# A change to a kernel

A Trainium2 kernel in raw Bass. Each change is traced through the code before it is run; then its result is given, and at the end why.

## The inputs

From the reference program:

~~~python
kernel_name = 'mk_gnn_ffn_d1_gnn_r8_a0ba56'
_drawn_inputs = setup_inputs
def setup_inputs(seed: int=0):
    np.random.seed(seed)
    _w = jnp.asarray
    def _rec_inputs():
        import jax
        import jax.numpy as jnp
        _gk = jax.random.key(seed)
        x = -6.415e-05 + 1 * jax.random.normal(jax.random.fold_in(_gk, 1), (1250, 512), jnp.float32)
        _s = jax.random.randint(jax.random.fold_in(_gk, 2), (10000,), 0, 1250, jnp.int32)
        _d = jax.random.randint(jax.random.fold_in(_gk, 3), (10000,), 0, 1250, jnp.int32)
        _loop = jnp.arange(1250, dtype=jnp.int32)
        src = jnp.concatenate([_s, _d, _loop])
        dst = jnp.concatenate([_d, _s, _loop])
        _o = jnp.argsort(dst, stable=True)
        src = src[_o]
        dst = dst[_o]
        edge_attr_512 = -8.16379e-05 + 0.999858 * jax.random.normal(jax.random.fold_in(_gk, 12), (21250, 512), jnp.float32)
        return (x, src, dst, edge_attr_512)
    x, src, dst, edge_attr_512 = _rec_inputs()
    def _L0_gnn_setup():
        import jax, jax.numpy as jnp
        import numpy as np
        N_NODES = 2500
        N_EDGES = 25000
        N_SEG = 16
        EXTENT = 32
        N_PATHS = 64
        OP_SIZE = N_SEG * EXTENT
        key = jax.random.key(seed)
        k1, k2, k3, k4, k5, k6 = jax.random.split(key, 6)
        x_nodes = jax.random.normal(k1, (N_NODES, OP_SIZE), dtype=jnp.float32)
        x_edges = jax.random.normal(k2, (N_EDGES, OP_SIZE), dtype=jnp.float32)
        path_coeffs = jax.random.normal(k3, (N_PATHS,), dtype=jnp.float32)
        src = jax.random.randint(k4, (N_EDGES,), 0, N_NODES, dtype=jnp.int64)
        dst = jax.random.randint(k5, (N_EDGES,), 0, N_NODES, dtype=jnp.int64)
        path_indices = jax.random.randint(k6, (N_PATHS, 3), 0, N_SEG, dtype=jnp.int64)
        return {'x_nodes': x_nodes, 'x_edges': x_edges, 'path_coeffs': path_coeffs, 'src': src, 'dst': dst, 'path_indices': path_indices}
    _L0_gnn_all = _L0_gnn_setup()
    _L0_gnn_in = {k: v for k, v in _L0_gnn_all.items() if k in ('path_coeffs', 'path_indices')}
    del _L0_gnn_all
    def _L0_ffn_setup():
        import jax, jax.numpy as jnp
        import numpy as np
        FP8_MAX = 448.0
        K, N = (512, 512)
        key = jax.random.key(seed)
        kx, kw = jax.random.split(key)
        x = jax.random.normal(kx, (8, 1024, K), dtype=jnp.float32)
        weight = jax.random.normal(kw, (K, N), dtype=jnp.float32) * 0.02
        return {'x': x, 'weight': weight}
    _L0_ffn_all = _L0_ffn_setup()
    _L0_ffn_in = {k: v for k, v in _L0_ffn_all.items() if k in ('weight',)}
    del _L0_ffn_all
    return {'x': x, 'src': src, 'dst': dst, 'edge_attr_512': edge_attr_512, 'L0_gnn_path_coeffs': _L0_gnn_in['path_coeffs'], 'L0_gnn_path_indices': _L0_gnn_in['path_indices'], 'L0_ffn_weight': _L0_ffn_in['weight']}
def setup_inputs(seed=0):
    import zlib
    import numpy as np
    out = dict(_drawn_inputs(seed))
    spreads = {}
    factors = {}
    for name, (base, spread) in spreads.items():
        noise = np.random.default_rng([zlib.crc32(name.encode()), seed]).standard_normal(out[name].shape)
        drawn = base * np.exp(spread * noise) if base else spread * noise
        out[name] = jnp.asarray(drawn.astype(out[name].dtype))
    for name, factor in factors.items():
        out[name] = (out[name] * factor).astype(out[name].dtype)
    return out
~~~

## The kernel

This version passes the check below. Parts that the changes do not touch are left out, as marked.

~~~python
import concourse.bass as bass
from concourse import mybir
from concourse.alu_op_type import AluOpType as ALU
from contextlib import ExitStack
NODES, EDGES, DIM, PATHS = 1250, 21250, 512, 64
SEGS, EXT = 16, 32
P = 128
QUARTERS, EIGHTH = 4, 8
QCOLS = SEGS * EIGHTH
WIN = 32
WIN_TILES, GROUP_TILES = 3, 12
GROUP_WINS = GROUP_TILES // WIN_TILES
FULL_TILES = EDGES // P
TAIL = EDGES - FULL_TILES * P
GROUPS = -(-(FULL_TILES + 1) // GROUP_TILES)
TILES = GROUPS * GROUP_TILES
WINS = TILES // WIN_TILES
PAIRS = GROUPS // 2
# ... lines 19 to 22 left out
AHEAD = 1
GEN_PASSES = -(-NODES // WIN)
TABLE_ROWS = NODES + WIN
NT = 10
LAST = NODES - (NT - 1) * P
HALF = NT // 2
# ... lines 29 to 38 stand in the diff
            ident_c, cols_c, elem_c, out):
    fp32, bf16, i32 = mybir.dt.float32, mybir.dt.bfloat16, mybir.dt.int32
    ACT = mybir.ActivationFunctionType
    AX = mybir.AxisListType.X
    ctx = ExitStack()
    with ctx:
        def sb(name, shape, dt=fp32):
            return ctx.enter_context(nc.sbuf_tensor(name, shape, dt))
        def pb(name, shape, dt=fp32):
            return ctx.enter_context(nc.psum_tensor(name, shape, dt))
        def sem(name):
            return ctx.enter_context(nc.semaphore(name))
        xn_dram = nc.dram_tensor("xn_dram", [NODES, DIM], fp32, kind="Internal").ap()
        table = nc.dram_tensor("sum_table", [QUARTERS, TABLE_ROWS, QCOLS], fp32, kind="Internal").ap()
        x1 = [sb(f"x1_{b}", [P, GROUP_TILES, DIM]) for b in range(2)]
        x2 = [sb(f"x2_{b}", [P, GROUP_TILES, DIM]) for b in range(2)]
# ... lines 55 to 57 left out
        sums = [sb(f"sums_{s}", [P, GROUP_WINS, CHUNK * EIGHTH]) for s in range(2)]
        sums_T = [sb(f"sums_T_{s}", [P, GROUP_WINS, P]) for s in range(2)]
        rows = [sb(f"rows_{b}", [P, GROUP_WINS, QCOLS]) for b in range(2)]
# ... lines 61 to 65 left out
        base_f = sb("base_f", [P, WINS])
        outside = sb("outside", [P, CHECKS])
# ... lines 68 to 70 left out
        row_near = sb("row_near", [1, WINS], i32)
        row_far_f = sb("row_far_f", [1, WINS])
        row_far = sb("row_far", [1, WINS], i32)
# ... lines 74 to 77 left out
        i3_sb = sb("i3_sb", [P, CHUNKS], i32)
        coef_sb = sb("coef_sb", [P, CHUNKS])
        i3_col = sb("i3_col", [P, CHUNKS])
        combine = sb("combine", [P, CHUNKS, QCOLS])
# ... lines 82 to 88 stand in the diff
        mv = sb("mv", [P, NT, 2])
        var_e = sb("var_e", [P, NT])
        std = sb("std", [P, NT])
        inv = sb("inv", [P, NT])
        quot = sb("quot", [P, NT])
        rstd = sb("rstd", [P, NT])
# ... lines 95 to 101 stand in the diff
        scale = sb("scale", [P, 2])
        scale_inv = sb("scale_inv", [P, 2])
        out_scale = sb("out_scale", [P, 1])
        nodes0 = prod[0][:, :, :, :].rearrange("p t q e -> p (t q e)")[:, 0:NT * DIM]\
            .rearrange("p (t c) -> p t c", c=DIM)
        normed0 = prod[1][:, :, :, :].rearrange("p t q e -> p (t q e)")[:, 0:NT * DIM]\
            .rearrange("p (t c) -> p t c", c=DIM)
        w_sb, w_tmp, w_exp = (sb(name, [P, QUARTERS, DIM])[:, :, :] for name in ("w_sb", "w_tmp", "w_exp"))
        nodes1 = x1[0][:, 0:NT, :]
        y = x2[0][:, 0:NT, :]
        expo = x2[1][:, 0:NT, :]
        yq = prod[0][:, :, :, :].rearrange("p t q e -> p (t q e)")[:, 0:NT * DIM // 2]\
            .bitcast(bf16).rearrange("p (t c) -> p t c", c=DIM)
        yqT = prod[0][:, :, :, :].rearrange("p t q e -> p (t q e)")[:, NT * DIM // 2:NT * DIM]\
            .bitcast(bf16).rearrange("p (t k c) -> p t k c", k=4, c=P)
        res = normed0
        acc = [pb(f"acc_{s}", [P, GROUP_WINS, CHUNK * EIGHTH]) for s in range(2)]
        turn = [pb(f"turn_{s}", [P, GROUP_WINS, P]) for s in range(2)]
# ... lines 120 to 126 stand in the diff
        s_dst = sem("s_dst")
        s_src_in = sem("s_src_in")
        s_paths = sem("s_paths")
        s_weight = sem("s_weight")
        s_init = sem("s_init")
        s_dve = sem("s_dve")
# ... lines 133 to 135 left out
        s_normed_out = sem("s_normed_out")
# ... lines 137 to 144 left out
        s_zero = sem("s_zero")
        s_x1 = [sem(f"s_x1_{b}") for b in range(2)]
        s_x2 = [sem(f"s_x2_{b}") for b in range(2)]
# ... lines 148 to 155 left out
        s_rows = [sem(f"s_rows_{b}") for b in range(2)]
        s_added = [sem(f"s_added_{b}") for b in range(2)]
        s_rows_free = [sem(f"s_rows_free_{b}") for b in range(2)]
        s_far = sem("s_far")
# ... lines 160 to 167 stand in the diff
        s_mx1 = sem("s_mx1")
        s_mxb = sem("s_mxb")
        s_norm = sem("s_norm")
        s_y = sem("s_y")
# ... lines 172 to 175 left out
        s_yq = sem("s_yq")
        s_yT = sem("s_yT")
        s_yTc = sem("s_yTc")
        s_mm = sem("s_mm")
# ... lines 180 to 186 stand in the diff
                near()
# ... lines 188 to 193 stand in the diff
            sp.dma_start(dst_sb[:, :], dst_t).then_inc(s_dst, 16)
            for i, (t0, t1) in enumerate(X_CUTS):
                full = min(t1, NT - 1)
                sp.dma_start(nodes0[:, t0:full, :],
# ... lines 198 to 203 stand in the diff
                             edges[bass.ds(row, MAIN_TILES * P), :].rearrange("(t p) c -> p t c", p=P))\
                    .then_inc(s_x2[b], 16)
                if not tail:
                    sp.dma_start(x2[b][:, MAIN_TILES:GROUP_TILES, :],
                                 edges[bass.ds(row + MAIN_TILES * P, 2 * P), :]
                                 .rearrange("(t p) c -> p t c", p=P)).then_inc(s_x2[b], 16)
                else:
                    sp.dma_start(x2[b][:, MAIN_TILES:GROUP_TILES, :],
                                 edges[EDGES - P:EDGES, :].rearrange("(o p) c -> p o c", o=1)
# ... lines 213 to 219 stand in the diff
                    for b in range(2):
                        sp.wait_ge(s_prod[1], AHEAD + (n * PAIRS + it) * CHUNKS + (2 * b - 2))
                        load(2 * it + b, b)
                with sp.Fori(1, PAIRS - 1) as it:
                    step(it)
                for b in range(2):
                    sp.wait_ge(s_prod[1], AHEAD + (n * PAIRS + PAIRS - 1) * CHUNKS + (2 * b - 2))
                    load(GROUPS - 2 + b, b, tail=(b == 1))
            def far(p):
                edge_pass(p)
                sp.wait_ge(s_rows_free[1], AHEAD + (p + 1) * PAIRS)
                sp.sem_inc(s_waited_sp, 1)
            def near():
                edge_pass(0)
                sp.wait_ge(s_prod[1], AHEAD + (PAIRS - 1) * CHUNKS + CHUNKS // 2)
                sp.wait_ge(s_rows_free[0], AHEAD + PAIRS)
                sp.wait_ge(s_rows_free[1], AHEAD + PAIRS - 1)
            sp.wait_ge(s_flag, 1)
# ... lines 238 to 248 stand in the diff
                sp.dma_start(out[t * P:t * P + n, :], res[0:n, t, :]).then_inc(s_out, 16)
            sp.wait_ge(s_out, 16 * NT)
        @block.gpsimd
        def _(pool):
            def take_wait():
                pool.sem_inc(s_waited_pool, 1)
            def indices(g, b):
                nc.gpsimd.tensor_copy(src_slot[b][:, :], src_sb[:, bass.ds(g * GROUP_TILES, GROUP_TILES)])\
                    .then_inc(s_src, 1)
            def gather(n, it, b):
                pool.wait_ge(s_src, (n * PAIRS + it) * 2 + (b + 1))
                take_wait()
                for t in range(GROUP_TILES):
                    nc.gpsimd.indirect_dma_start(
# ... lines 263 to 285 stand in the diff
                with pool.Fori(1, PAIRS) as it:
                    for b in range(2):
                        k = n * PAIRS + it
                        pool.wait_ge(s_prod[1], AHEAD + k * CHUNKS + (2 * b - 2))
# ... lines 290 to 298 stand in the diff
            nc.gpsimd.memset(row_far_f[:, :], 0.0).then_inc(s_far, 1)
            pool.wait_ge(s_far, 1)
            nc.gpsimd.tensor_copy(row_far[:, :], row_far_f[:, :]).then_inc(s_far, 1)
            pool.wait_ge(s_src_in, 16)
            pool.wait_ge(s_flag, 1)
            pool.wait_ge(s_far, 2)
# ... lines 305 to 314 stand in the diff
                pool.wait_ge(s_far, p * 3 + 4)
                take_wait()
# ... lines 317 to 323 stand in the diff
            def link(ins):
                chain[0] += 1
                ins.then_inc(s_dve, 1)
                dve.wait_ge(s_dve, chain[0])
            def layer_stats(nodes, t0, t1, landed=()):
                tiles = range(t0, t1)
                first = chain[0]
                for t in tiles:
                    if t in landed:
                        dve.wait_ge(*landed[t])
                    chain[0] += 1
                    nc.vector.bn_stats(stats[:, t, :], nodes[:, t, :]).then_inc(s_dve, 1)
                for i, t in enumerate(tiles):
                    dve.wait_ge(s_dve, first + i + 1)
                    chain[0] += 1
                    nc.vector.bn_aggr(mv[:, t, :], stats[:, t, :]).then_inc(s_dve, 1)
                dve.wait_ge(s_dve, chain[0])
                nc.vector.tensor_scalar(var_e[:, t0:t1], mv[:, t0:t1, 1], 1e-5, None, ALU.add).then_inc(s_var, 1)
            def rstd_of(t0, t1, k):
                cs = slice(t0, t1)
                dve.wait_ge(s_std, k)
                link(nc.vector.reciprocal(inv[:, cs], std[:, cs]))
                link(nc.vector.tensor_tensor(quot[:, cs], var_e[:, cs], inv[:, cs], ALU.mult))
                link(nc.vector.tensor_tensor(quot[:, cs], quot[:, cs], std[:, cs], ALU.add))
                link(nc.vector.tensor_scalar(quot[:, cs], quot[:, cs], 0.5, None, ALU.mult))
                link(nc.vector.reciprocal(rstd[:, cs], quot[:, cs]))
# ... lines 350 to 354 left out
            def weight_to_fp8():
# ... lines 356 to 361 left out
                nc.vector.tensor_tensor(wq[:, :, :], w_tmp, w_exp, ALU.subtract).then_inc(s_wmax, 1)
            for s in range(2):
                dve.sem_inc(s_prod[s], AHEAD)
            nc.vector.memset(nodes0[96:P, NT - 1, :], 0.0).then_inc(s_zrow, 1)
            link(nc.vector.memset(ones[:, :], 1.0))
# ... lines 367 to 369 left out
            link(nc.vector.tensor_tensor(rel_near[:, :].rearrange("p (w t) -> p w t", t=WIN_TILES),
                                         dst_f[:, :].rearrange("p (w t) -> p w t", t=WIN_TILES),
                                         small[:, 0:WINS].rearrange("p (w o) -> p w o", o=1)
                                         .broadcast_to((P, WINS, WIN_TILES)), ALU.subtract))
            nc.vector.tensor_copy(row_near[:, :], small[0:1, 0:WINS])
            link(nc.vector.tensor_copy(base_f[:, :], small[:, 0:WINS]))
# ... lines 376 to 387 stand in the diff
            landed = {t0: (s_nodes[i], 16 if i < len(X_CUTS) - 1 else 32) for i, (t0, _) in enumerate(X_CUTS)}
            for h in range(2):
                layer_stats(nodes0, h * HALF, (h + 1) * HALF, landed)
                rstd_of(h * HALF, (h + 1) * HALF, h + 1)
                for t in range(h * HALF, (h + 1) * HALF):
                    last = nc.vector.tensor_scalar(normed0[:, t, :], nodes0[:, t, :], mv[:, t, 0:1],
                                                   rstd[:, t:t + 1], ALU.subtract, ALU.mult)
                last.then_inc(s_normed, 1)
            dve.wait_ge(s_const, 16 * 3)
            link(nc.vector.tensor_copy(rel_far[:, :], dst_f[:, :]))
            for rel in (rel_near, rel_far):
                nc.vector.memset(rel[:, FULL_TILES + 1:TILES], -1e5)
                link(nc.vector.tensor_tensor(rel[:, FULL_TILES:FULL_TILES + 1], rel[:, FULL_TILES:FULL_TILES + 1],
                                             elem[:, 1:2], ALU.add))
            dve.wait_ge(s_paths, 16 * 3)
            nc.vector.tensor_scalar(off_a[:, :], paths_sb[:, :, 0], float(EXT), None, ALU.mult)
            link(nc.vector.tensor_scalar(packed_f[:, :], paths_sb[:, :, 1], float(EXT * 65536), None, ALU.mult))
            link(nc.vector.tensor_tensor(packed_f[:, :], packed_f[:, :], off_a[:, :], ALU.add))
            link(nc.vector.tensor_copy(packed[:, :], packed_f[:, :]))
            link(nc.vector.tensor_scalar(i3_col[:, :], i3_sb[:, :], float(EIGHTH), elem[:, 0:1], ALU.mult, ALU.add))
            for c in range(CHUNKS):
# ... lines 409 to 414 stand in the diff
                                    apply_absolute_value=True).then_inc(s_wmax, 1)
            dve.wait_ge(s_mxT, 1)
            nc.vector.reduce_max(mx_all[:, 1:2], small[0:1, 128:256], AX).then_inc(s_mx1, 1)
# ... lines 418 to 420 left out
            regs = [dve.alloc_register(f"path_{p}") for p in range(PATHS // 2)]
            ra, rb = dve.alloc_register("off_a"), dve.alloc_register("off_b")
            def windows(rel, g, b):
                nc.vector.tensor_tensor(
                    onehot[b][:, :, :],
                    rel[:, bass.ds(g * GROUP_TILES, GROUP_TILES)].rearrange("p (t o) -> p t o", o=1)
                    .broadcast_to((P, GROUP_TILES, WIN)),
                    cols[:, 0:WIN].rearrange("p (o n) -> p o n", o=1).broadcast_to((P, GROUP_TILES, WIN)),
                    ALU.is_equal).then_inc(s_onehot[b], 1)
# ... lines 430 to 432 left out
            def edge_pass(n, rel):
                with dve.Fori(0, PAIRS) as it:
                    k = n * PAIRS + it
                    for b in range(2):
                        load_paths(0)
                        dve.wait_ge(s_x1[b], k * (16 * GROUP_TILES) + 16 * GROUP_TILES)
                        dve.wait_ge(s_x2[b], k * 32 + 32)
                        for c in range(CHUNKS):
                            s = c % 2
                            dve.wait_ge(s_scattered[s], AHEAD + k * CHUNKS + (2 * b + c // 2))
                            if c == 0:
                                windows(rel, 2 * it + b, b)
                            for q in range(CHUNK):
                                r = regs[(c % 2) * CHUNK + q]
                                dve.reg_alu(ra, r, 0xFFFF, ALU.bitwise_and)
                                dve.reg_alu(rb, r, 16, ALU.logical_shift_right)
                                a = dve.snap(ra, min_val=0, max_val=DIM - EXT)
                                bb = dve.snap(rb, min_val=0, max_val=DIM - EXT)
                                last = nc.vector.tensor_tensor(prod[s][:, :, q, :], x1[b][:, :, bass.ds(a, EXT)],
                                                               x2[b][:, :, bass.ds(bb, EXT)], ALU.mult)
                            last.then_inc(s_prod[s], 1)
                            if c == 1:
                                load_paths(2)
            def far(p):
                dve.wait_ge(s_far, p * 3 + 2)
# ... lines 458 to 474 stand in the diff
            nc.vector.reduce_max(mx_all[:, 0:1], small[0:1, 128:256], AX).then_inc(s_mx1, 1)
            dve.wait_ge(s_mxb, 2)
            fp8_scale(0)
# ... lines 478 to 508 stand in the diff
            act.dma_start(src_sb[:, :], src_t).then_inc(s_src_in, 16)
            act.dma_start(ident[:, :], ident_c).then_inc(s_const, 16)
            act.dma_start(cols[:, :], cols_c).then_inc(s_const, 16)
            act.dma_start(elem[:, :], elem_c).then_inc(s_const, 16)
# ... lines 513 to 515 left out
            def roots(k, t0, t1):
                act.wait_ge(s_var, k)
                cs = slice(t0, t1)
                nc.scalar.activation(std[:, cs], var_e[:, cs], ACT.Sqrt).then_inc(s_std, 1)
            roots(1, 0, HALF)
            act.wait_ge(s_normed, 1)
            act.dma_start(xn_dram[0:HALF * P, :].rearrange("(t p) c -> p t c", p=P),
                          normed0[:, 0:HALF, :]).then_inc(s_normed_out, 16)
# ... lines 524 to 526 left out
            act.dma_start(xn_dram[HALF * P:(NT - 1) * P, :].rearrange("(t p) c -> p t c", p=P),
                          normed0[:, HALF:NT - 1, :]).then_inc(s_normed_out, 16)
            act.dma_start(xn_dram[(NT - 1) * P:NODES, :], normed0[0:LAST, NT - 1, :]).then_inc(s_normed_out, 16)
            act.wait_ge(s_zero, 1)
            act.wait_ge(s_x1[0], 16 * GROUP_TILES)
            for q in range(QUARTERS):
                act.dma_start(table[q, NODES:TABLE_ROWS, :], zeros[0:WIN, :]).then_inc(s_table_init, 16)
            act.dma_start(table[:, 0:NODES, :], x_quarters).then_inc(s_table_init, 16)
            act.wait_ge(s_flag, 1)
            for ahead in (*s_sums, *s_sums_T, *s_rows):
                act.sem_inc(ahead, AHEAD)
            def edge_pass(n):
                with act.Fori(0, PAIRS) as it:
                    k = n * PAIRS + it
                    for c in range(BODY_CHUNKS + 1):
                        s = c % 2
                        if c >= 1:
                            act.wait_ge(s_turned[1 - s], k * CHUNKS + ((c - 1) // 2 + 1))
                            nc.scalar.activation(sums_T[1 - s][:, :, :], turn[1 - s][:, :, :], ACT.Copy)\
                                .then_inc(s_sums_T[1 - s], 1)
                        if c < BODY_CHUNKS:
                            act.wait_ge(s_scattered[s], AHEAD + k * CHUNKS + (c // 2 + 1))
                            nc.scalar.activation(sums[s][:, :, :], acc[s][:, :, :], ACT.Copy).then_inc(s_sums[s], 1)
                        if c in (CHUNKS, 2 * CHUNKS):
                            b = c // CHUNKS - 1
                            act.wait_ge(s_combined[b], k + 1)
# ... lines 553 to 584 stand in the diff
                pe.sem_inc(s_scattered[s], AHEAD)
            pe.wait_ge(s_dstf, 1)
            nc.tensor.matmul(small[:, 0:WINS], ones[0:1, :], dst_f[0:1, 0:TILES:WIN_TILES], start=True, stop=True)\
                .then_inc(s_base, 1)
# ... lines 589 to 602 left out
            def scatter(k, b, c):
# ... lines 604 to 606 left out
                pe.wait_ge(s_prod[s], AHEAD + k * CHUNKS + (2 * b + c // 2 + 1))
                pe.wait_ge(s_sums[s], AHEAD + k * CHUNKS + (2 * b + c // 2))
                for t in range(GROUP_TILES):
                    for q in range(QUARTERS):
                        last = nc.tensor.matmul(acc[s][32 * q:32 * q + 32, t // WIN_TILES, :], onehot[b][:, t, :],
                                                prod[s][:, t, :, EIGHTH * q:EIGHTH * q + EIGHTH],
                                                start=(t == 0), stop=(t == GROUP_TILES - 1),
                                                skip_group_check=True)
                last.then_inc(s_scattered[s], 1)
            def turn_chunk(k, c):
                s = c % 2
                pe.wait_ge(s_sums[s], AHEAD + k * CHUNKS + (c // 2 + 1))
                pe.wait_ge(s_sums_T[s], AHEAD + k * CHUNKS + c // 2)
                for w in range(GROUP_WINS):
                    last = nc.tensor.transpose(turn[s][:, w, :], sums[s][:, w, :], ident[:, :])
                last.then_inc(s_turned[s], 1)
            def combine_chunk(k, c):
                s, b, cc = c % 2, c // CHUNKS, c % CHUNKS
                pe.wait_ge(s_sums_T[s], AHEAD + k * CHUNKS + (c // 2 + 1))
                if cc == 0:
                    pe.wait_ge(s_rows[b], AHEAD + k)
                for w in range(GROUP_WINS):
                    last = nc.tensor.matmul(comb[b][:, w, :], sums_T[s][:, w, :], combine[:, cc, :],
                                            start=(cc == 0 and w == 0), stop=(cc == CHUNKS - 1),
                                            skip_group_check=True)
                if cc == CHUNKS - 1:
                    last.then_inc(s_combined[b], 1)
            def edge_pass(n):
                with pe.Fori(0, PAIRS) as it:
                    k = n * PAIRS + it
                    for c in range(BODY_CHUNKS + 1):
                        if c >= 1:
                            turn_chunk(k, c - 1)
                        if c < BODY_CHUNKS:
# ... lines 641 to 661 stand in the diff
                            last = nc.tensor.matmul(ffn_out[t % 4], yqT[:, t, q, :], wq[:, q, :],
                                                    start=(q == 0), stop=(q == QUARTERS - 1))
                        last.then_inc(s_mm, 1)
def kernel(x, src, dst, edge_attr_512, L0_gnn_path_coeffs, L0_gnn_path_indices, L0_ffn_weight):
    import numpy as np
    import concourse.bacc as bacc
    from concourse.bass_utils import run_bass_kernel_spmd
# ... lines 669 to 675 stand in the diff
        "edges": edges,
        "src_t": src[order].reshape(TILES, P).T,
        "dst_t": dst[order].reshape(TILES, P).T,
        "paths": paths,
        "i3_rep": np.repeat(paths[:, 2].reshape(CHUNKS, CHUNK), EIGHTH, 1).T,
        "coef_rep": np.repeat(coef.reshape(CHUNKS, CHUNK), EIGHTH, 1).T,
        "weight_q": weight.reshape(SEGS, QUARTERS, EIGHTH, SEGS, QUARTERS, EIGHTH).transpose(1, 0, 2, 4, 3, 5)
        .reshape(QUARTERS, P, DIM),
        "ident_c": np.eye(P, dtype=np.float32),
        "cols_c": np.tile(np.arange(P, dtype=np.float32), (P, 1)),
        "elem_c": elem.astype(np.float32),
# ... lines 687 to 696 left out
~~~

## The check

Each version is built for the chip and then run in the instruction-level simulator with its race detector on. The run must end, and the outputs must be finite and agree with the reference within bounds. A version can fail by a data race, a semaphore race, a deadlock, NaN or inf, wrong values, a read of memory that it has not written, or a refusal by the build. The simulator fills memory that was never written with NaN and refuses most reads of bytes that still belong to an earlier tile.

## Change 1, to the kernel above

~~~diff
--- before.py
+++ after.py
@@ -29,10 +29,11 @@
 X_CUTS = [(0, 3), (3, HALF), (HALF, 8), (8, NT)]
 EARLY = NT - 1
 LAST_WINS = WINS - GROUP_WINS
-ORDERED = WINS - 2
-CHECKS = TILES + ORDERED + GROUP_WINS
-PAIR = 2
-NPAIRS = NT // PAIR
+CHECKS = TILES + GROUP_WINS
+FIRST_TILES = 5
+UNITS = [(0, 1), (1, 3), (3, 5), (5, 7), (7, 9), (9, NT)]
+NU = len(UNITS)
+Y_BEFORE_ROOT = 4
 FP8_MAX = 448.0
 F32_ROUND = 1.5 * 2.0 ** 20
 def gnn_ffn(nc, x, x_quarters, edges, src_t, dst_t, paths, i3_rep, coef_rep, weight_q,
@@ -82,7 +83,9 @@
         ident = sb("ident", [P, P])
         ident_b = sb("ident_b", [P, P], bf16)
         cols = sb("cols", [P, P])
-        elem = sb("elem", [P, 2])
+        elem = sb("elem", [P, 3])
+        last_at = sb("last_at", [P, GROUP_WINS])
+        place = sb("place", [P, GROUP_WINS, P])
         ones = sb("ones", [P, P])
         zeros = sb("zeros", [P, QCOLS])
         stats = sb("stats", [P, NT, 6])
@@ -95,7 +98,7 @@
         wq = sb("wq", [P, QUARTERS, DIM], bf16)
         mx = sb("mx", [P, 2])
         mx_tile = sb("mx_tile", [P, NT])
-        shift = sb("shift", [P, NT])
+        shift = sb("shift", [P, EARLY])
         mx_all = sb("mx_all", [1, 2])
         mx_bc = sb("mx_bc", [P, 2])
         mx_inv = sb("mx_inv", [P, 2])
@@ -120,7 +123,8 @@
         comb = [pb(f"comb_{b}", [P, GROUP_WINS, QCOLS]) for b in range(2)]
         small = pb("small", [P, 512])
         turn_b = [turn[s][:, :, :].rearrange("p w c -> p (w c)").bitcast(bf16)
-                  .rearrange("p (t q c) -> p t q c", t=PAIR, q=QUARTERS) for s in range(2)]
+                  .rearrange("p (t q c) -> p t q c", t=2, q=QUARTERS) for s in range(2)]
+        last_sums = comb[0][:, :, :].rearrange("p w c -> p (w c)")
         ffn_out = [t[:, :, :].rearrange("p a b -> p (a b)") for t in (*comb, *acc)]
         s_const = sem("s_const")
         s_nodes = [sem(f"s_nodes_{i}") for i in range(len(X_CUTS))]
@@ -160,8 +164,9 @@
         s_waited_pool = sem("s_waited_pool")
         s_waited_dve = sem("s_waited_dve")
         s_waited_sp = sem("s_waited_sp")
-        s_table_done = sem("s_table_done")
-        s_back = [sem(f"s_back_{h}") for h in range(2)]
+        s_place = sem("s_place")
+        s_placed = sem("s_placed")
+        s_back = sem("s_back")
         s_zrow = sem("s_zrow")
         s_wmax = sem("s_wmax")
         s_mxT = sem("s_mxT")
@@ -180,7 +185,7 @@
         s_res = sem("s_res")
         s_out = sem("s_out")
         block = ctx.enter_context(nc.Block())
-        def branch_on(eng, near, far):
+        def branch_on(eng, near, far, far_end=None):
             flag = eng.alloc_register("flag")
             eng.load(flag, far_flag[0:1, 0:1])
             with eng.If_eq(flag, 0):
@@ -188,6 +193,8 @@
             with eng.Else():
                 with eng.Fori(0, GEN_PASSES) as p:
                     far(p)
+                if far_end is not None:
+                    far_end()
             eng.nop()
         @block.sync
         def _(sp):
@@ -198,6 +205,12 @@
                              x[t0 * P:full * P, :].rearrange("(t p) c -> p t c", p=P)).then_inc(s_nodes[i], 16)
             sp.wait_ge(s_zrow, 1)
             sp.dma_start(nodes0[0:LAST, NT - 1, :], x[(NT - 1) * P:NODES, :]).then_inc(s_nodes[-1], 16)
+            def load_first():
+                for t0, t1 in ((0, FIRST_TILES), (FIRST_TILES, GROUP_TILES)):
+                    if t0 > 0:
+                        sp.wait_ge(s_normed_out, 16 * 3)
+                    sp.dma_start(x2[0][:, t0:t1, :], edges[t0 * P:t1 * P, :].rearrange("(t p) c -> p t c", p=P))\
+                        .then_inc(s_x2[0], 16)
             def load(g, b, tail=False):
                 row = g * (GROUP_TILES * P)
                 sp.dma_start(x2[b][:, 0:MAIN_TILES, :],
@@ -213,7 +226,7 @@
                                  .broadcast_to((P, 2, DIM))).then_inc(s_x2[b], 16)
             def edge_pass(n):
                 sp.wait_ge(s_prod[1], n * (PAIRS * CHUNKS) + AHEAD)
-                load(0, 0)
+                load_first()
                 sp.wait_ge(s_x1[0], n * (16 * PAIRS * GROUP_TILES) + 16 * GROUP_TILES)
                 load(1, 1)
                 def step(it):
@@ -238,11 +251,9 @@
             branch_on(sp, near, far)
             for q in range(QUARTERS):
                 sp.dma_start(nodes1[:, 0:EARLY, q * QCOLS:(q + 1) * QCOLS],
-                             table[q, 0:EARLY * P, :].rearrange("(t p) c -> p t c", p=P)).then_inc(s_back[0], 16)
-            sp.wait_ge(s_table_done, 1)
-            sp.wait_ge(s_zrow, 2)
+                             table[q, 0:EARLY * P, :].rearrange("(t p) c -> p t c", p=P)).then_inc(s_back, 16)
             sp.dma_start(nodes1[0:LAST, NT - 1, :].rearrange("p (q c) -> p q c", q=QUARTERS),
-                         table[:, EARLY * P:NODES, :].rearrange("q p c -> p q c")).then_inc(s_back[1], 16)
+                         table[:, EARLY * P:NODES, :].rearrange("q p c -> p q c")).then_inc(s_back, 16)
             for t in range(NT):
                 sp.wait_ge(s_res, t + 1)
                 n = P if t < NT - 1 else LAST
@@ -263,23 +274,20 @@
                         out=x1[b][:, t, :], out_offset=None, in_=xn_dram,
                         in_offset=bass.IndirectOffsetOnAxis(ap=src_slot[b][:, t:t + 1], axis=0))\
                         .then_inc(s_x1[b], 16)
-            def add_rows(n, it, b, row_of, regs, steps):
+            def add_rows(n, it, b, row_of, regs):
                 pool.load(regs, row_of[0:1, bass.ds((2 * it + b) * GROUP_WINS, GROUP_WINS)])
                 k = n * PAIRS + it
                 pool.wait_ge(s_table_init, 16 * (1 + QUARTERS))
                 pool.wait_ge(s_rows[b], AHEAD + k + 1)
-                done = 0
-                for step in steps:
-                    for w in step:
-                        row = pool.snap(regs[w], min_val=0, max_val=TABLE_ROWS - WIN)
-                        pool.dma_start(table[:, bass.ds(row, WIN), :], rows[b][:, w, :], accum_op=ALU.add)\
-                            .then_inc(s_added[b], 16)
-                    done += len(step)
-                    pool.wait_ge(s_added[b], k * (16 * GROUP_WINS) + 16 * done)
-                    if done < GROUP_WINS:
+                for w in range(GROUP_WINS):
+                    row = pool.snap(regs[w], min_val=0, max_val=TABLE_ROWS - WIN)
+                    pool.dma_start(table[:, bass.ds(row, WIN), :], rows[b][:, w, :], accum_op=ALU.add)\
+                        .then_inc(s_added[b], 16)
+                    pool.wait_ge(s_added[b], k * (16 * GROUP_WINS) + 16 * (w + 1))
+                    if w < GROUP_WINS - 1:
                         take_wait()
                 pool.sem_inc(s_rows_free[b], 1)
-            def edge_pass(n, row_of, regs, steps):
+            def edge_pass(n, row_of, regs, last_slots):
                 for b in range(2):
                     indices(b, b)
                     gather(n, 0, b)
@@ -290,9 +298,9 @@
                         take_wait()
                         indices(2 * it + b, b)
                         gather(n, it, b)
-                        add_rows(n, it - 1, b, row_of, regs, steps)
-                for b in range(2):
-                    add_rows(n, PAIRS - 1, b, row_of, regs, steps)
+                        add_rows(n, it - 1, b, row_of, regs)
+                for b in last_slots:
+                    add_rows(n, PAIRS - 1, b, row_of, regs)
             for b in range(2):
                 pool.sem_inc(s_rows_free[b], AHEAD)
             nc.gpsimd.memset(zeros[:, :], 0.0).then_inc(s_zero, 1)
@@ -305,10 +313,10 @@
             pool.wait_ge(s_normed_out, 16 * 3)
             regs = [pool.alloc_register(f"row_{w}") for w in range(GROUP_WINS)]
             def near():
-                edge_pass(0, row_near, regs, steps=((0, 2), (1, 3)))
+                edge_pass(0, row_near, regs, last_slots=(0,))
             def far(p):
                 pool.wait_ge(s_ready, 1)
-                edge_pass(p, row_far, regs, steps=((0,), (1,), (2,), (3,)))
+                edge_pass(p, row_far, regs, last_slots=(0, 1))
                 nc.gpsimd.tensor_scalar(rel_far[:, :], rel_far[:, :], float(-WIN), None, ALU.add).then_inc(s_far, 1)
                 nc.gpsimd.tensor_scalar(row_far_f[:, :], row_far_f[:, :], float(WIN), None, ALU.add)\
                     .then_inc(s_far, 1)
@@ -317,7 +325,6 @@
                 nc.gpsimd.tensor_copy(row_far[:, :], row_far_f[:, :]).then_inc(s_far, 1)
                 pool.wait_ge(s_far, p * 3 + 5)
             branch_on(pool, near, far)
-            pool.nop().then_inc(s_table_done, 1)
         @block.vector
         def _(dve):
             chain = [0]
@@ -376,12 +383,8 @@
             nc.vector.tensor_scalar(outside[:, 0:TILES], rel_near[:, :], 0.0, None, ALU.is_lt)
             link(nc.vector.tensor_scalar(above[:, :], rel_near[:, :], float(WIN - 1), None, ALU.is_gt))
             nc.vector.tensor_tensor(outside[:, 0:TILES], outside[:, 0:TILES], above[:, :], ALU.add)
-            link(nc.vector.tensor_tensor(outside[:, TILES:TILES + ORDERED], base_f[:, 2:WINS], base_f[:, 0:ORDERED],
-                                         ALU.subtract))
-            nc.vector.tensor_scalar(outside[:, TILES:TILES + ORDERED], outside[:, TILES:TILES + ORDERED],
-                                    float(WIN), None, ALU.is_lt)
-            link(nc.vector.tensor_scalar(outside[:, TILES + ORDERED:CHECKS], base_f[:, LAST_WINS:WINS],
-                                         float(EARLY * P), None, ALU.is_lt))
+            link(nc.vector.tensor_scalar(outside[:, TILES:CHECKS], base_f[:, LAST_WINS:WINS], float(EARLY * P), None,
+                                         ALU.is_lt))
             nc.vector.reduce_sum(outside_n[:, :], outside[:, :], AX).then_inc(s_outside, 1)
             dve.wait_ge(s_outside_sum, 1)
             nc.vector.tensor_copy(far_flag[:, :], small[0:1, 64:65]).then_inc(s_flag, 1)
@@ -409,6 +412,11 @@
                 last = nc.vector.tensor_scalar(combine[:, c, :], cols[:, :], i3_col[:, c:c + 1], coef_sb[:, c:c + 1],
                                                ALU.is_equal, ALU.mult)
             last.then_inc(s_combine, 1)
+            link(nc.vector.tensor_scalar(last_at[:, :], base_f[:, LAST_WINS:WINS], elem[:, 2:3], None, ALU.add))
+            for w in range(GROUP_WINS):
+                last = nc.vector.tensor_scalar(place[:, w, :], cols[:, :], last_at[:, w:w + 1], None, ALU.is_equal)
+            last.then_inc(s_place, 1)
+            nc.vector.memset(mx_tile[:, :], 0.0)
             nc.vector.tensor_copy(ident_b[:, :], ident[:, :]).then_inc(s_ready, 1)
             dve.wait_ge(s_weight, 16)
             nc.vector.tensor_reduce(mx[:, 1:2], w_sb.rearrange("p a b -> p (a b)"), AX, ALU.max,
@@ -458,17 +466,26 @@
                 dve.sem_inc(s_waited_dve, 1)
                 edge_pass(p, rel_far)
             branch_on(dve, lambda: edge_pass(0, rel_near), far)
-            nc.vector.memset(nodes1[96:P, NT - 1, :], 0.0).then_inc(s_zrow, 1)
-            for h, (t0, t1) in enumerate(((0, EARLY), (EARLY, NT))):
-                layer_stats(nodes1, t0, t1, {t0: (s_back[h], 16 * QUARTERS if h == 0 else 16)})
-                rstd_of(t0, t1, 3 + h)
-                nc.vector.scalar_tensor_tensor(out=shift[:, t0:t1], in0=mv[:, t0:t1, 0], scalar=-1.0,
-                                               in1=rstd[:, t0:t1], op0=ALU.mult, op1=ALU.mult).then_inc(s_norm, 1)
-                for t in range(t0, t1):
-                    dve.wait_ge(s_y, t + 1)
-                    nc.vector.tensor_reduce(mx_tile[:, t:t + 1], y[:, t, :], AX, ALU.max,
-                                            apply_absolute_value=True).then_inc(s_dve, 1)
-                    chain[0] += 1
+            def row_max(t, n):
+                chain[0] += 1
+                nc.vector.tensor_reduce(mx_tile[0:n, t:t + 1], y[0:n, t, :], AX, ALU.max,
+                                        apply_absolute_value=True).then_inc(s_dve, 1)
+            dve.wait_ge(s_back, 16 * (QUARTERS + 1))
+            layer_stats(nodes1, 0, EARLY)
+            rstd_of(0, EARLY, 3)
+            nc.vector.scalar_tensor_tensor(out=shift[:, :], in0=mv[:, 0:EARLY, 0], scalar=-1.0,
+                                           in1=rstd[:, 0:EARLY], op0=ALU.mult, op1=ALU.mult).then_inc(s_norm, 1)
+            dve.wait_ge(s_placed, 1)
+            link(nc.vector.tensor_tensor(nodes1[0:LAST, NT - 1, :], nodes1[0:LAST, NT - 1, :], last_sums[0:LAST, :],
+                                         ALU.add))
+            layer_stats(nodes1, EARLY, NT)
+            rstd_of(EARLY, NT, 4)
+            link(nc.vector.tensor_scalar(y[:, NT - 1, :], nodes1[:, NT - 1, :], mv[:, NT - 1, 0:1],
+                                         rstd[:, NT - 1:NT], ALU.subtract, ALU.mult))
+            row_max(NT - 1, LAST)
+            for t in range(EARLY):
+                dve.wait_ge(s_y, t + 1)
+                row_max(t, P)
             dve.wait_ge(s_dve, chain[0])
             nc.vector.reduce_max(mx[:, 0:1], mx_tile[:, :], AX).then_inc(s_wmax, 1)
             dve.wait_ge(s_mxT, 2)
@@ -478,31 +495,31 @@
             nc.vector.scalar_tensor_tensor(out=out_scale[:, :], in0=scale_inv[:, 0:1], scalar=-1.0,
                                            in1=scale_inv[:, 1:2], op0=ALU.mult, op1=ALU.mult).then_inc(s_xscale, 1)
             def clip(i):
-                ts = slice(PAIR * i, PAIR * i + PAIR)
+                ts = slice(*UNITS[i])
                 dve.wait_ge(s_v, i + 1)
                 link(nc.vector.tensor_scalar(y[:, ts, :], y[:, ts, :], FP8_MAX, -FP8_MAX, ALU.min, ALU.max))
                 nc.vector.tensor_scalar(expo[:, ts, :].bitcast(i32), y[:, ts, :].bitcast(i32), 0x7F800000, None,
                                         ALU.bitwise_and).then_inc(s_expo, 1)
-            def round_pair(i):
-                ts = slice(PAIR * i, PAIR * i + PAIR)
+            def round_unit(i):
+                ts = slice(*UNITS[i])
                 dve.wait_ge(s_magic, i + 1)
                 link(nc.vector.scalar_tensor_tensor(out=y[:, ts, :], in0=expo[:, ts, :], scalar=F32_ROUND * 2.0 ** -6,
                                                     in1=y[:, ts, :], op0=ALU.max, op1=ALU.add))
                 nc.vector.scalar_tensor_tensor(out=yq[:, ts, :], in0=expo[:, ts, :], scalar=F32_ROUND * 2.0 ** -6,
                                                in1=y[:, ts, :], op0=ALU.max, op1=ALU.subtract).then_inc(s_yq, 1)
             def results(i):
-                for t in range(PAIR * i, PAIR * i + PAIR):
+                for t in range(*UNITS[i]):
                     dve.wait_ge(s_mm, t + 1)
                     nc.vector.scalar_tensor_tensor(out=res[:, t, :], in0=ffn_out[t % 4], scalar=out_scale[:, 0:1],
                                                    in1=nodes1[:, t, :], op0=ALU.mult, op1=ALU.add).then_inc(s_res, 1)
             clip(0)
-            for i in range(NPAIRS):
-                if i + 1 < NPAIRS:
+            for i in range(NU):
+                if i + 1 < NU:
                     clip(i + 1)
-                round_pair(i)
+                round_unit(i)
                 if i >= 2:
                     results(i - 2)
-            for i in range(NPAIRS - 2, NPAIRS):
+            for i in range(NU - 2, NU):
                 results(i)
         @block.scalar
         def _(act):
@@ -553,32 +570,35 @@
                             act.wait_ge(s_rows_free[b], AHEAD + k)
                             nc.scalar.activation(rows[b][:, :, :], comb[b][:, :, :], ACT.Copy).then_inc(s_rows[b], 1)
             branch_on(act, lambda: edge_pass(0), edge_pass)
-            for h, (t0, t1) in enumerate(((0, EARLY), (EARLY, NT))):
-                roots(3 + h, t0, t1)
-                act.wait_ge(s_norm, h + 1)
-                for t in range(t0, t1):
-                    nc.scalar.activation(y[:, t, :], nodes1[:, t, :], ACT.Identity, bias=shift[:, t:t + 1],
-                                         scale=rstd[:, t:t + 1]).then_inc(s_y, 1)
+            roots(3, 0, EARLY)
+            act.wait_ge(s_norm, 1)
+            for t in range(EARLY):
+                if t == Y_BEFORE_ROOT:
+                    roots(4, EARLY, NT)
+                nc.scalar.activation(y[:, t, :], nodes1[:, t, :], ACT.Identity, bias=shift[:, t:t + 1],
+                                     scale=rstd[:, t:t + 1]).then_inc(s_y, 1)
             def scaled(i):
-                ts = slice(PAIR * i, PAIR * i + PAIR)
+                ts = slice(*UNITS[i])
                 nc.scalar.activation(y[:, ts, :], y[:, ts, :], ACT.Copy, scale=scale[:, 0:1]).then_inc(s_v, 1)
             def magic(i):
-                ts = slice(PAIR * i, PAIR * i + PAIR)
+                ts = slice(*UNITS[i])
                 act.wait_ge(s_expo, i + 1)
                 nc.scalar.activation(expo[:, ts, :], expo[:, ts, :], ACT.Copy, scale=F32_ROUND).then_inc(s_magic, 1)
             def turned(i):
                 act.wait_ge(s_yT, i + 1)
-                nc.scalar.activation(yqT[:, PAIR * i:PAIR * i + PAIR, :, :], turn_b[i % 2], ACT.Copy).then_inc(s_yTc, 1)
+                t0, t1 = UNITS[i]
+                nc.scalar.activation(yqT[:, t0:t1, :, :], turn_b[i % 2][:, 0:t1 - t0, :, :], ACT.Copy)\
+                    .then_inc(s_yTc, 1)
             act.wait_ge(s_xscale, 1)
             scaled(0)
             scaled(1)
-            for i in range(NPAIRS):
+            for i in range(NU):
                 magic(i)
-                if i + 2 < NPAIRS:
+                if i + 2 < NU:
                     scaled(i + 2)
                 if i >= 1:
                     turned(i - 1)
-            turned(NPAIRS - 1)
+            turned(NU - 1)
         @block.tensor
         def _(pe):
             for s in range(2):
@@ -641,21 +661,40 @@
                             scatter(k, c // CHUNKS, c % CHUNKS)
                         if c >= 1:
                             combine_chunk(k, c - 1)
-            branch_on(pe, lambda: edge_pass(0), edge_pass)
+            def near():
+                edge_pass(0)
+                pe.wait_ge(s_rows[1], AHEAD + PAIRS)
+                pe.wait_ge(s_place, 1)
+                for q in range(QUARTERS):
+                    ps = slice(WIN * q, WIN * q + WIN)
+                    for w in range(GROUP_WINS):
+                        last = nc.tensor.matmul(last_sums[:, q * QCOLS:(q + 1) * QCOLS], place[ps, w, :],
+                                                rows[1][ps, w, :], start=(w == 0 and q == 0),
+                                                stop=(w == GROUP_WINS - 1), skip_group_check=True)
+                last.then_inc(s_placed, 1)
+            def far_end():
+                pe.wait_ge(s_zero, 1)
+                pe.wait_ge(s_rows[1], AHEAD + GEN_PASSES * PAIRS)
+                for q in range(QUARTERS):
+                    last = nc.tensor.matmul(last_sums[:, q * QCOLS:(q + 1) * QCOLS], zeros[:, :], zeros[:, :],
+                                            start=(q == 0), stop=True, skip_group_check=True)
+                last.then_inc(s_placed, 1)
+            branch_on(pe, near, edge_pass, far_end)
             spread_max(0, 3)
-            for i in range(NPAIRS + 1):
-                if i < NPAIRS:
+            for i in range(NU + 1):
+                if i < NU:
                     pe.wait_ge(s_yq, i + 1)
                     if i >= 2:
                         pe.wait_ge(s_yTc, i - 1)
-                    for h in range(PAIR):
+                    t0, t1 = UNITS[i]
+                    for t in range(t0, t1):
                         for q in range(QUARTERS):
-                            last = nc.tensor.transpose(turn_b[i % 2][:, h, q, :],
-                                                       yq[:, PAIR * i + h, q * P:(q + 1) * P], ident_b[:, :])
+                            last = nc.tensor.transpose(turn_b[i % 2][:, t - t0, q, :], yq[:, t, q * P:(q + 1) * P],
+                                                       ident_b[:, :])
                     last.then_inc(s_yT, 1)
                 if i >= 1:
                     pe.wait_ge(s_yTc, i)
-                    for t in range(PAIR * (i - 1), PAIR * i):
+                    for t in range(*UNITS[i - 1]):
                         if t >= 4:
                             pe.wait_ge(s_res, t - 3)
                         for q in range(QUARTERS):
@@ -669,7 +708,8 @@
     x, src, dst, edges, coef, paths, weight = (np.asarray(a) for a in (
         x, src, dst, edge_attr_512, L0_gnn_path_coeffs, L0_gnn_path_indices, L0_ffn_weight))
     order = np.concatenate([np.arange(FULL_TILES * P)] + [np.arange(EDGES - P, EDGES)] * 2)
-    elem = np.stack([np.arange(P) % EIGHTH, np.where(np.arange(P) < P - TAIL, -1e5, 0.0)], 1)
+    elem = np.stack([np.arange(P) % EIGHTH, np.where(np.arange(P) < P - TAIL, -1e5, 0.0),
+                     np.arange(P) % WIN - EARLY * P], 1)
     arrays = {
         "x": x,
         "x_quarters": x.reshape(NODES, SEGS, QUARTERS, EIGHTH).transpose(2, 0, 1, 3).reshape(QUARTERS, NODES, QCOLS),
~~~

### Trace

1. Diff hunks in order.
- Constants: `ORDERED` goes, `CHECKS` becomes `TILES + GROUP_WINS`; `FIRST_TILES`, `UNITS`, `NU`, `Y_BEFORE_ROOT` arrive.
- SBUF: `elem` gets a third column; `last_at`, `place` are new; `shift` shrinks to `EARLY` columns.
- PSUM: `last_sums` is a view of `comb[0]`, one bank.
- Semaphores: `s_table_done` goes; `s_place`, `s_placed` arrive; `s_back` becomes one.
- `branch_on` gains `far_end`.
- SP: `load_first` splits group 0 of `x2[0]`; the `s_table_done` and `s_zrow` 2 waits go.
- Pool: row adds run one at a time; in `near` slot 1 of the last pair is not added.
- DVE: order check removed; `place` and a memset of `mx_tile` added; second layer norm rewritten; tile 9 of `y` made on DVE.
- ACT: `y` for nine tiles, `roots(4)` at t = 4; units replace pairs.
- PE: `near` and `far_end` write `last_sums`; unit loops.
- Host: `elem` column 2 is `p % 32 - EARLY*P`.

2. Numbers. FULL_TILES = 166, GROUPS = 14, TILES = 168, WINS = 56, PAIRS = 7, LAST_WINS = 52. EARLY = 9, EARLY*P = 1152, LAST = 98. The four chunks per slot follow from the 2-per-slot counts on `s_prod`.

3. Are serial adds enough once the order check is gone? Each DMA is followed by `pool.wait_ge(s_added[b], k * (16 * GROUP_WINS) + 16 * (w + 1))`: for k = 0 this is 16, 32, 48, 64; for k = 6 it ends at 448. One accumulate is in flight at a time, and slot 1 starts after slot 0. The Trainium skill's DMA page asks for a completion wait between accumulates to the same bytes, and this line gives it.

4. Does anybody wait for the omitted add? In `near`, `s_rows_free[1]` ends at AHEAD + 6. SP waits for `AHEAD + PAIRS - 1` on it, and ACT's last use at k = 6 waits for AHEAD + 6. `s_rows_free[0]` reaches AHEAD + 7. Neither wait starves. In `far`, `last_slots=(0, 1)` supplies AHEAD + 7(p+1).

5. Is the table complete at the reload? The two `s_rows_free` waits cover all adds that are issued in `near`. In `far` the slot 1 wait covers slot 0, which the Pool finished earlier. So removing `s_table_done` leaves no hole. `s_back` gets five DMAs, and DVE waits for 80, their full sum.

6. `load_first`: two DMAs, +32 on `s_x2[0]`, matching `k * 32 + 32`. Its wait for `s_normed_out` at 48 is met by ACT DMAs that follow DVE normalisation; those need only `x` loads already issued by SP. No cycle.

7. Does `place` hold the right thing? `last_at` = base + p % 32 - 1152, linked; `elem`, `cols` come after the `s_const` wait for 48, and `base_f` is linked earlier. `place[p, w, m]` is 1 at m = base - 1152 + j. The flag check admits only bases of at least 1152, so m starts at 0 or above; entries past 127 find no column and belong to nodes past 1249. Rows 32q..32q+31 of `rows[1]` hold quarter q, and the output columns `q * QCOLS` agree with `nodes1`. The values are right if the matmuls land.

8. Could tile 9's partitions 98 to 127 be unwritten, now that the memset is gone? `nodes1` is `x1[0]`; the last gather filled slot 9 on all 128 partitions, and DVE waited for it. The bytes are finite. `row_max(NT - 1, LAST)` leaves them out of the maximum, and `mx_tile` was zeroed. Only 98 rows are stored.

9. Semaphores of the second norm. DVE raises `s_var` to 3, ACT root 3, DVE raises `s_norm` to 1, ACT does `y` 0..3, then waits for `s_var` 4. DVE gets there after `s_placed`, which PE gives after `s_rows[1]` = AHEAD + 7 and `s_place`. ACT raised `s_rows[1]` before leaving its edge pass. `s_y` reaches 9, the last count waited for. This ends.

10. Units. Unit 0 has tile 0, unit 2 tiles 3 and 4, unit 5 tile 9. PE trip 3 computes unit 2: t = 4 waits for `s_res` 1, from `results(0)` in DVE trip 2. Trip 5 computes tiles 7, 8, waiting for `s_res` 5, which is tile 4, from `results(2)` in trip 4. Trip 6, t = 9, waits for `s_res` 6, tile 5, from `results(3)` in trip 5. Two bf16 tiles of 4 x 128 fill 2 KiB, one `turn` bank; reuse waits for `s_yTc` i - 1. No cycle.

11. Who else uses `comb[0]`? ACT's last copy from it precedes its copy into `rows[1]` on the same strict FIFO queue; PE waits for `s_rows[1]` at AHEAD + 7. DVE reads it after `s_placed`, with one PSUM input, and tile 0's FFN matmul comes after `s_wmax`, behind that read. Cross-engine order holds.

12. Do the new matmuls conflict among themselves? The lines:
`ps = slice(WIN * q, WIN * q + WIN)`
`nc.tensor.matmul(last_sums[:, q * QCOLS:(q + 1) * QCOLS], place[ps, w, :], rows[1][ps, w, :], ...`
For q = 0 the operands lie on partitions 0..31, for q = 1 on 32..63, then 64..95 and 96..127. K = 32, M = 128, N = 128. Each q is thus a different row tile, (32q, 0), as the row position follows the operands' start partition. All sixteen write the one bank `comb[0]`, all four quadrants, each q in different columns.

13. Accumulation flags: only q = 0, w = 0 has `start`, clearing the whole bank; later quarters find clear bits on w = 0 and overwrite, then add. That is legal if writes land in order.

14. Does queue order suffice between q = 0, w = 3 and q = 1, w = 0? The Trainium skill's TensorE page says matmuls of different row groups run concurrently, about 4 ns apart. Its PSUM page says different row tiles may not access one bank at the same time, that software must synchronise them, and that 4 or more fp32 columns per matmul raise the collision error. Disjoint columns do not help, since the bank and quadrant are shared. Between q's there is no wait; only `last.then_inc(s_placed, 1)` follows all sixteen. The three boundaries q = 0/1, 1/2, 2/3 are each unordered. The older `scatter` differs: it uses all 128 rows and distinct column quadrants. `far_end` uses K = 128, one row tile, and is free of this.

15. Remaining: the new buffers add about 2 KiB and `outside` shrinks; the total cannot be formed because declarations are left out.

16. Weighing: every count, reload and value closes. The one open fault is the unsynchronised row tiles in `near`, on the path with flag 0, which the sorted edges most likely take. The forecast is a PSUM bank conflict in the `last_sums` matmuls; the doubt is whether the detector orders all matmuls of one queue, in which case the version would pass.

Verdict before the run: it fails with a data race (chance of passing: 46 in 100).

### Result

The version failed with a data race.

~~~text
PsumBankConflict: PSUM bank conflict (core 0): PE WRITE(comb_0) and the earlier PE WRITE(comb_0) both use PSUM bank 4, partitions 0-31, and nothing orders them: the earlier instruction is PE instruction #3144 and engine PE is only synchronized with PE instructions through #3140. PSUM collision: two Tensor Engine matmuls from different row tiles (stationary operands at SBUF partitions 0 and 32, tiling mode 32x128) write the same PSUM bank quadrant (partitions 0-127 and 0-127) without ordering. The PE array runs different row tiles of one tiling mode concurrently; on trn2 this is NRT error 1004 (PSUM_COLLISION) at 4 or more fp32 columns per matmul and silently wrong sums at 1-2 columns.
Prior Instruction I-6087 :  PE Matmult out=[dt.float32@comb_0_set:[[512, 128], [1, 128]]] in=[dt.float32@rows_1_set+384:[[512, 32], [1, 128]], dt.float32@place_set+384:[[512, 32], [1, 128]]] start_tensor_calc=False stop_tensor_calc=True tile_size=(32, 128) tile_position=(0, 0) 
Current Instruction I-6088 :  PE Matmult out=[dt.float32@comb_0_set+128:[[512, 128], [1, 128]]] in=[dt.float32@rows_1_set+16384:[[512, 32], [1, 128]], dt.float32@place_set+16384:[[512, 32], [1, 128]]] start_tensor_calc=False stop_tensor_calc=False tile_size=(32, 128) tile_position=(32, 0) 
~~~

## Trying a fix

Step 14 found this. The message's tile positions (0, 0) and (32, 0) are q = 0, w = 3 and q = 1, w = 0, both writing `comb_0`. A completion wait is owed at all three quarter boundaries; `s_placed`, counted per quarter, supplies it.

~~~diff
--- before.py
+++ after.py
@@ -476,5 +476,5 @@
             nc.vector.scalar_tensor_tensor(out=shift[:, :], in0=mv[:, 0:EARLY, 0], scalar=-1.0,
                                            in1=rstd[:, 0:EARLY], op0=ALU.mult, op1=ALU.mult).then_inc(s_norm, 1)
-            dve.wait_ge(s_placed, 1)
+            dve.wait_ge(s_placed, QUARTERS)
             link(nc.vector.tensor_tensor(nodes1[0:LAST, NT - 1, :], nodes1[0:LAST, NT - 1, :], last_sums[0:LAST, :],
                                          ALU.add))
@@ -667,4 +667,6 @@
                 pe.wait_ge(s_place, 1)
                 for q in range(QUARTERS):
+                    if q > 0:
+                        pe.wait_ge(s_placed, q)
                     ps = slice(WIN * q, WIN * q + WIN)
                     for w in range(GROUP_WINS):
@@ -672,5 +674,5 @@
                                                 rows[1][ps, w, :], start=(w == 0 and q == 0),
                                                 stop=(w == GROUP_WINS - 1), skip_group_check=True)
-                last.then_inc(s_placed, 1)
+                    last.then_inc(s_placed, 1)
             def far_end():
                 pe.wait_ge(s_zero, 1)
@@ -679,5 +681,5 @@
                     last = nc.tensor.matmul(last_sums[:, q * QCOLS:(q + 1) * QCOLS], zeros[:, :], zeros[:, :],
                                             start=(q == 0), stop=True, skip_group_check=True)
-                last.then_inc(s_placed, 1)
+                    last.then_inc(s_placed, 1)
             branch_on(pe, near, edge_pass, far_end)
             spread_max(0, 3)
~~~

Each row tile now starts only after the previous quarter's last matmul has completed, so the three boundaries are ordered. Both branches raise `s_placed` to 4, and DVE waits for `QUARTERS` = 4, so neither branch starves it. No memory is added and the accumulation flags stay. The remaining risk is a fault in the rewritten second norm or the unit loops that this early stop hid; their counts closed in the trace, so a pass is likely. Chance of passing: 80 in 100.

The patched version passed the check.

The run confirms that the three waits order the row tiles and that the second norm and unit loops, hidden before, pass. The patch cures the fault and gives up overlap between the quarters. In `far_end` all matmuls are one row tile; its extra increments only match the count of `QUARTERS`. The first run had taken `near`, so the `far_end` hunk is not proven; the patched version was not run on a chip.

## Why change 1 failed

The deciding rule is in the first run's message and in the Trainium skill's PSUM page: different row tiles may not write one bank at the same time, and software must order them. Before the change, slot 1 of the last pair went to the table through the Pool's accumulating DMAs, so these row-tiled matmuls did not exist. A chip would be harmed: at 128 fp32 columns per matmul, message and skill page both give error 1004.

The trace in hindsight. The forecast was right, and by the right cause: steps 12 and 14 decided the case and hold. The counts recomputed (56 windows, 1152, 98, five DMAs making 80, `s_y` 9) hold. Step 6 says "only `x` loads" too narrowly: DVE's queue reaches the normalisation after the window checks, which also need the `dst_t` load and PE's sums. SP issues that load before the `x` loads, so its conclusion of no cycle stands. The first result settles the doubt in step 16: the detector does not take one queue's order as enough for different row tiles of one tiling mode that write the same PSUM bank quadrant. It also shows that the `near` matmuls were reached. Step 15 left the space total open because of left-out lines; the build accepted it. The patched version passed with one bank and the flags of step 13 unchanged, so no second fault was hidden on the path that ran.

To carry over. When a change adds matmuls of one tiling mode whose operands start at different 32-partition offsets, check that each row tile writes its own PSUM bank or quadrant or is ordered by a wait or an explicit drain; disjoint columns and queue order do not separate them.
